# Order of the first pair's maximum exchange and the output-weight split in the start-up of the first attention, on the tensor and vector queues

A Trainium2 kernel in raw Bass, reviewed for correctness before it was run.

## The reference

~~~python
import numpy as np
import jax
import jax.numpy as jnp
def _softmax(x, axis=-1):
    return jax.nn.softmax(x, axis=axis)
def _gelu(x):
    return jax.nn.gelu(x, approximate=True)
def _silu(x):
    return jax.nn.silu(x)
def _sigmoid(x):
    return jax.nn.sigmoid(x)
def _layernorm(x, axis=-1, eps=1e-05):
    m = jnp.mean(x, axis=axis, keepdims=True)
    v = jnp.var(x, axis=axis, keepdims=True)
    return (x - m) / jnp.sqrt(v + eps)
def _scatter_add(tgt, idx, src, axis=0):
    return tgt.at[idx].add(src)
def _segment_sum(src, seg, n):
    return jax.ops.segment_sum(src, seg, n)
kernel_name = 'mk_seq_postln_d2_jaxref_r8_9afc93'
def setup_inputs(seed: int=0):
    np.random.seed(seed)
    _w = jnp.asarray
    def _L0_attn_setup():
        import jax, jax.numpy as jnp
        import numpy as np
        NUM_HEADS = 16
        HIDDEN = 256
        HEAD_DIM = HIDDEN // NUM_HEADS
        ROTARY_DIM = HEAD_DIM // 4
        ROPE_BASE = 10000.0
        def _rope_angles(seq_len, dtype=jnp.float32):
            inv_freq = 1.0 / ROPE_BASE ** (jnp.arange(0, ROTARY_DIM, 2, dtype=dtype) / ROTARY_DIM)
            t = jnp.arange(seq_len, dtype=dtype)
            freqs = jnp.einsum('s,d->sd', t, inv_freq)
            emb = jnp.concatenate([freqs, freqs], axis=-1)
            return (jnp.cos(emb), jnp.sin(emb))
        def _rotate_half(x):
            x1, x2 = jnp.split(x, 2, axis=-1)
            return jnp.concatenate([-x2, x1], axis=-1)
        key = jax.random.key(seed)
        k1, k2, k3 = jax.random.split(key, 3)
        B, S = (2, 256)
        scale_qkv = 1.0 / np.sqrt(HIDDEN)
        return {'hidden_states': jax.random.normal(k1, (B, S, HIDDEN), dtype=jnp.float32), 'w_qkv': jax.random.normal(k2, (HIDDEN, 3 * HIDDEN), dtype=jnp.float32) * scale_qkv, 'b_qkv': jnp.zeros((3 * HIDDEN,), dtype=jnp.float32), 'w_out': jax.random.normal(k3, (HIDDEN, HIDDEN), dtype=jnp.float32) * scale_qkv, 'b_out': jnp.zeros((HIDDEN,), dtype=jnp.float32)}
    _L0_attn_in = _L0_attn_setup()
    def _L0_ffn_setup():
        import jax, jax.numpy as jnp
        import numpy as np
        import math
        B, S, D = (2, 256, 256)
        P = 4
        PW = 2
        L = 2
        STD = 0.02
        EPS = 1e-05
        def _layer_norm(x, g, b):
            m = jnp.mean(x, axis=-1, keepdims=True)
            v = jnp.mean(jnp.square(x - m), axis=-1, keepdims=True)
            return (x - m) * jax.lax.rsqrt(v + EPS) * g + b
        key = jax.random.key(seed)
        ks = jax.random.split(key, 16)
        n = lambda k, shape: jax.random.normal(k, shape, dtype=jnp.float32) * STD
        inp = {'x': jax.random.normal(ks[0], (B, S, D), dtype=jnp.float32), 'amp_w': n(ks[1], (D, D)), 'amp_b': jnp.zeros((D,), jnp.float32), 'ph_w': n(ks[2], (D, D)), 'ph_b': jnp.zeros((D,), jnp.float32), 'ent_w': n(ks[3], (L, D, P * D)), 'ent_b': jnp.zeros((L, P * D), jnp.float32), 'ent_pw': n(ks[4], (L, P * D, D)), 'ent_pb': jnp.zeros((L, D), jnp.float32), 'path_w': n(ks[5], (L, PW, D, D)), 'path_b': jnp.zeros((L, PW, D), jnp.float32), 'phase': jax.random.normal(ks[6], (L, PW, D), dtype=jnp.float32), 'ln3_g': jnp.ones((L, D), jnp.float32), 'ln3_b': jnp.zeros((L, D), jnp.float32), 'ln4_g': jnp.ones((L, D), jnp.float32), 'ln4_b': jnp.zeros((L, D), jnp.float32)}
        return inp
    _L0_ffn_in = _L0_ffn_setup()
    def _L1_attn_setup():
        import jax, jax.numpy as jnp
        import numpy as np
        B, T, C, H = (4, 512, 256, 16)
        Dh = C // H
        def _feature_map(x):
            return jax.nn.elu(x) + 1.0
        key = jax.random.key(seed)
        ks = jax.random.split(key, 7)
        s = 0.02
        return {'x': jax.random.normal(ks[0], (B, T, C), dtype=jnp.float32), 'cos': jax.random.uniform(ks[1], (T, Dh), dtype=jnp.float32), 'sin': jax.random.uniform(ks[2], (T, Dh), dtype=jnp.float32), 'Wq': jax.random.normal(ks[3], (C, C), dtype=jnp.float32) * s, 'Wk': jax.random.normal(ks[4], (C, C), dtype=jnp.float32) * s, 'Wv': jax.random.normal(ks[5], (C, C), dtype=jnp.float32) * s, 'Wo': jax.random.normal(ks[6], (C, C), dtype=jnp.float32) * s}
    _L1_attn_in = _L1_attn_setup()
    def _L1_ffn_setup():
        import jax, jax.numpy as jnp
        import numpy as np
        N_BLOCKS = 6
        DIM = 256
        HIDDEN = 4 * DIM
        LN_EPS = 1e-05
        W_SCALE = 0.02
        def _block(x, w1, b1, w2, b2):
            h = jax.nn.gelu(jnp.einsum('bsd,hd->bsh', x, w1) + b1, approximate=False)
            return jnp.einsum('bsh,dh->bsd', h, w2) + b2 + x
        def _layernorm(x, g, b):
            mu = jnp.mean(x, axis=-1, keepdims=True)
            var = jnp.mean(jnp.square(x - mu), axis=-1, keepdims=True)
            return (x - mu) * jax.lax.rsqrt(var + LN_EPS) * g + b
        key = jax.random.key(seed)
        ks = jax.random.split(key, 4)
        x = jax.random.normal(ks[0], (4, 256, DIM), dtype=jnp.float32)
        W1 = jax.random.normal(ks[1], (N_BLOCKS, HIDDEN, DIM), dtype=jnp.float32) * W_SCALE
        B1 = jnp.zeros((N_BLOCKS, HIDDEN), dtype=jnp.float32)
        W2 = jax.random.normal(ks[2], (N_BLOCKS, DIM, HIDDEN), dtype=jnp.float32) * W_SCALE
        B2 = jnp.zeros((N_BLOCKS, DIM), dtype=jnp.float32)
        LN_G = jnp.ones((N_BLOCKS - 1, DIM), dtype=jnp.float32)
        LN_B = jnp.zeros((N_BLOCKS - 1, DIM), dtype=jnp.float32)
        return {'x': x, 'W1': W1, 'B1': B1, 'W2': W2, 'B2': B2, 'LN_G': LN_G, 'LN_B': LN_B}
    _L1_ffn_in = _L1_ffn_setup()
    _d = {'L0_attn_hidden_states': _L0_attn_in['hidden_states'], 'L0_attn_w_qkv': _L0_attn_in['w_qkv'], 'L0_attn_b_qkv': _L0_attn_in['b_qkv'], 'L0_attn_w_out': _L0_attn_in['w_out'], 'L0_attn_b_out': _L0_attn_in['b_out'], 'L0_ffn_amp_w': _L0_ffn_in['amp_w'], 'L0_ffn_amp_b': _L0_ffn_in['amp_b'], 'L0_ffn_ph_w': _L0_ffn_in['ph_w'], 'L0_ffn_ph_b': _L0_ffn_in['ph_b'], 'L0_ffn_ent_w': _L0_ffn_in['ent_w'], 'L0_ffn_ent_b': _L0_ffn_in['ent_b'], 'L0_ffn_ent_pw': _L0_ffn_in['ent_pw'], 'L0_ffn_ent_pb': _L0_ffn_in['ent_pb'], 'L0_ffn_path_w': _L0_ffn_in['path_w'], 'L0_ffn_path_b': _L0_ffn_in['path_b'], 'L0_ffn_phase': _L0_ffn_in['phase'], 'L0_ffn_ln3_g': _L0_ffn_in['ln3_g'], 'L0_ffn_ln3_b': _L0_ffn_in['ln3_b'], 'L0_ffn_ln4_g': _L0_ffn_in['ln4_g'], 'L0_ffn_ln4_b': _L0_ffn_in['ln4_b'], 'L1_attn_cos': _L1_attn_in['cos'], 'L1_attn_sin': _L1_attn_in['sin'], 'L1_attn_Wq': _L1_attn_in['Wq'], 'L1_attn_Wk': _L1_attn_in['Wk'], 'L1_attn_Wv': _L1_attn_in['Wv'], 'L1_attn_Wo': _L1_attn_in['Wo'], 'L1_ffn_W1': _L1_ffn_in['W1'], 'L1_ffn_B1': _L1_ffn_in['B1'], 'L1_ffn_W2': _L1_ffn_in['W2'], 'L1_ffn_B2': _L1_ffn_in['B2'], 'L1_ffn_LN_G': _L1_ffn_in['LN_G'], 'L1_ffn_LN_B': _L1_ffn_in['LN_B']}
    _x0 = _d['L0_attn_hidden_states']
    _d['L0_attn_hidden_states'] = jax.random.normal(jax.random.fold_in(jax.random.key(seed), 1), (4, 512, 256), dtype=_x0.dtype)
    del _x0
    return _d
def reference(L0_attn_hidden_states, L0_attn_w_qkv, L0_attn_b_qkv, L0_attn_w_out, L0_attn_b_out, L0_ffn_amp_w, L0_ffn_amp_b, L0_ffn_ph_w, L0_ffn_ph_b, L0_ffn_ent_w, L0_ffn_ent_b, L0_ffn_ent_pw, L0_ffn_ent_pb, L0_ffn_path_w, L0_ffn_path_b, L0_ffn_phase, L0_ffn_ln3_g, L0_ffn_ln3_b, L0_ffn_ln4_g, L0_ffn_ln4_b, L1_attn_cos, L1_attn_sin, L1_attn_Wq, L1_attn_Wk, L1_attn_Wv, L1_attn_Wo, L1_ffn_W1, L1_ffn_B1, L1_ffn_W2, L1_ffn_B2, L1_ffn_LN_G, L1_ffn_LN_B):
    def _L0_attn_ref(hidden_states, w_qkv, b_qkv, w_out, b_out):
        import jax, jax.numpy as jnp
        import numpy as np
        NUM_HEADS = 16
        HIDDEN = 256
        HEAD_DIM = HIDDEN // NUM_HEADS
        ROTARY_DIM = HEAD_DIM // 4
        ROPE_BASE = 10000.0
        def _rope_angles(seq_len, dtype=jnp.float32):
            inv_freq = 1.0 / ROPE_BASE ** (jnp.arange(0, ROTARY_DIM, 2, dtype=dtype) / ROTARY_DIM)
            t = jnp.arange(seq_len, dtype=dtype)
            freqs = jnp.einsum('s,d->sd', t, inv_freq)
            emb = jnp.concatenate([freqs, freqs], axis=-1)
            return (jnp.cos(emb), jnp.sin(emb))
        def _rotate_half(x):
            x1, x2 = jnp.split(x, 2, axis=-1)
            return jnp.concatenate([-x2, x1], axis=-1)
        B, S, H = hidden_states.shape
        qkv = jnp.einsum('bsh,hf->bsf', hidden_states, w_qkv) + b_qkv
        qkv = qkv.reshape(B, S, NUM_HEADS, 3 * HEAD_DIM)
        q = jnp.transpose(qkv[..., :HEAD_DIM], (0, 2, 1, 3))
        k = jnp.transpose(qkv[..., HEAD_DIM:2 * HEAD_DIM], (0, 2, 1, 3))
        v = jnp.transpose(qkv[..., 2 * HEAD_DIM:], (0, 2, 1, 3))
        cos, sin = _rope_angles(S, q.dtype)
        q_rot, q_pass = (q[..., :ROTARY_DIM], q[..., ROTARY_DIM:])
        k_rot, k_pass = (k[..., :ROTARY_DIM], k[..., ROTARY_DIM:])
        q_rot = q_rot * cos + _rotate_half(q_rot) * sin
        k_rot = k_rot * cos + _rotate_half(k_rot) * sin
        q = jnp.concatenate([q_rot, q_pass], axis=-1)
        k = jnp.concatenate([k_rot, k_pass], axis=-1)
        scores = jnp.einsum('bhqd,bhkd->bhqk', q, k)
        causal = jnp.tril(jnp.ones((S, S), dtype=bool))
        scores = jnp.where(causal, scores, jnp.float32(-jnp.inf).astype(scores.dtype))
        probs = jax.nn.softmax(scores, axis=-1)
        attn = jnp.einsum('bhqk,bhkd->bhqd', probs, v)
        attn = jnp.transpose(attn, (0, 2, 1, 3)).reshape(B, S, H)
        return jnp.einsum('bsh,hf->bsf', attn, w_out) + b_out
    def _L0_ffn_ref(x, amp_w, amp_b, ph_w, ph_b, ent_w, ent_b, ent_pw, ent_pb, path_w, path_b, phase, ln3_g, ln3_b, ln4_g, ln4_b):
        import jax, jax.numpy as jnp
        import numpy as np
        import math
        B, S, D = (2, 256, 256)
        P = 4
        PW = 2
        L = 2
        STD = 0.02
        EPS = 1e-05
        def _layer_norm(x, g, b):
            m = jnp.mean(x, axis=-1, keepdims=True)
            v = jnp.mean(jnp.square(x - m), axis=-1, keepdims=True)
            return (x - m) * jax.lax.rsqrt(v + EPS) * g + b
        amp = jax.nn.sigmoid(x @ amp_w + amp_b)
        ph = jnp.tanh(x @ ph_w + ph_b) * math.pi
        h = (jnp.cos(ph) + jnp.sin(ph)) * amp
        for l in range(L):
            e = h @ ent_w[l] + ent_b[l]
            ent = e @ ent_pw[l] + ent_pb[l]
            h = _layer_norm(h + ent, ln3_g[l], ln3_b[l])
            t = jnp.einsum('bsd,pdf->pbsf', h, path_w[l]) + path_b[l][:, None, None, :]
            mod = jnp.cos(phase[l]) + jnp.sin(phase[l])
            interf = jnp.sum(t * mod[:, None, None, :], axis=0)
            h = _layer_norm(h + interf, ln4_g[l], ln4_b[l])
        return h
    def _L1_attn_ref(x, cos, sin, Wq, Wk, Wv, Wo):
        import jax, jax.numpy as jnp
        import numpy as np
        B, T, C, H = (4, 512, 256, 16)
        Dh = C // H
        def _feature_map(x):
            return jax.nn.elu(x) + 1.0
        b, t, c = x.shape
        h, dh = (H, c // H)
        def proj(W):
            y = jnp.einsum('btc,oc->bto', x, W)
            return y.reshape(b, t, h, dh).transpose(0, 2, 1, 3)
        q = _feature_map(proj(Wq))
        k = _feature_map(proj(Wk))
        v = proj(Wv)
        kv = jnp.einsum('bhtd,bhte->bhde', k, v)
        z = 1.0 / (jnp.einsum('bhtd,bhd->bht', q, k.sum(axis=2)) + 1e-06)
        out = jnp.einsum('bhtd,bhde,bht->bhte', q, kv, z)
        out = out.transpose(0, 2, 1, 3).reshape(b, t, c)
        return jnp.einsum('btc,oc->bto', out, Wo)
    def _L1_ffn_ref(x, W1, B1, W2, B2, LN_G, LN_B):
        import jax, jax.numpy as jnp
        import numpy as np
        N_BLOCKS = 6
        DIM = 256
        HIDDEN = 4 * DIM
        LN_EPS = 1e-05
        W_SCALE = 0.02
        def _block(x, w1, b1, w2, b2):
            h = jax.nn.gelu(jnp.einsum('bsd,hd->bsh', x, w1) + b1, approximate=False)
            return jnp.einsum('bsh,dh->bsd', h, w2) + b2 + x
        def _layernorm(x, g, b):
            mu = jnp.mean(x, axis=-1, keepdims=True)
            var = jnp.mean(jnp.square(x - mu), axis=-1, keepdims=True)
            return (x - mu) * jax.lax.rsqrt(var + LN_EPS) * g + b
        for i in range(N_BLOCKS):
            x = _block(x, W1[i], B1[i], W2[i], B2[i])
            if i < N_BLOCKS - 1:
                x = _layernorm(x, LN_G[i], LN_B[i])
        return x
    x = L0_attn_hidden_states
    x = _layernorm(x + _L0_attn_ref(x, L0_attn_w_qkv, L0_attn_b_qkv, L0_attn_w_out, L0_attn_b_out), axis=-1)
    x = _layernorm(x + _L0_ffn_ref(x, L0_ffn_amp_w, L0_ffn_amp_b, L0_ffn_ph_w, L0_ffn_ph_b, L0_ffn_ent_w, L0_ffn_ent_b, L0_ffn_ent_pw, L0_ffn_ent_pb, L0_ffn_path_w, L0_ffn_path_b, L0_ffn_phase, L0_ffn_ln3_g, L0_ffn_ln3_b, L0_ffn_ln4_g, L0_ffn_ln4_b), axis=-1)
    x = _layernorm(x + _L1_attn_ref(x, L1_attn_cos, L1_attn_sin, L1_attn_Wq, L1_attn_Wk, L1_attn_Wv, L1_attn_Wo), axis=-1)
    x = _layernorm(x + _L1_ffn_ref(x, L1_ffn_W1, L1_ffn_B1, L1_ffn_W2, L1_ffn_B2, L1_ffn_LN_G, L1_ffn_LN_B), axis=-1)
    return x
_drawn_inputs = setup_inputs
def setup_inputs(seed=0):
    import zlib
    import numpy as np
    out = dict(_drawn_inputs(seed))
    spreads = {'L0_attn_b_qkv': (0.0, 0.1),
     'L0_attn_b_out': (0.0, 0.1),
     'L0_ffn_amp_b': (0.0, 0.1),
     'L0_ffn_ph_b': (0.0, 0.1),
     'L0_ffn_ent_b': (0.0, 0.1),
     'L0_ffn_ent_pb': (0.0, 0.1),
     'L0_ffn_path_b': (0.0, 0.1),
     'L0_ffn_ln3_g': (1.0, 0.2),
     'L0_ffn_ln3_b': (0.0, 0.1),
     'L0_ffn_ln4_g': (1.0, 0.2),
     'L0_ffn_ln4_b': (0.0, 0.1),
     'L1_ffn_B1': (0.0, 0.1),
     'L1_ffn_B2': (0.0, 0.1),
     'L1_ffn_LN_G': (1.0, 0.2),
     'L1_ffn_LN_B': (0.0, 0.1)}
    factors = {}
    for name, (base, spread) in spreads.items():
        noise = np.random.default_rng([zlib.crc32(name.encode()), seed]).standard_normal(out[name].shape)
        drawn = base * np.exp(spread * noise) if base else spread * noise
        out[name] = jnp.asarray(drawn.astype(out[name].dtype))
    for name, factor in factors.items():
        out[name] = (out[name] * factor).astype(out[name].dtype)
    return out
~~~

## The kernel before

This version passed the check below.

Parts that the change does not touch are left out, as marked.

~~~python
from contextlib import ExitStack
import numpy as np
import concourse.bass as bass
from concourse import mybir
ALU = mybir.AluOpType
ACT = mybir.ActivationFunctionType
F32 = mybir.dt.float32
F32R = mybir.dt.float32r
I32 = mybir.dt.int32
P = 128
B, S, D = 4, 512, 256
RT = S // P
KC = D // P
NT = B * RT
H, DH = 16, 16
PAIRS = H // 2
SLOT = 64
STAGES = 4
M0 = 1024
MC0 = M0 // P
BLOCKS = 6
HID = 1024
FC = HID // P
EPS = 1e-5
MASKED = -1e30
ROUND_MAGIC = 1.5 * 2.0 ** 23
TWO_PI = (6.28125, float(np.float32(2 * np.pi - 6.28125)),
          float(2 * np.pi - 6.28125 - np.float64(np.float32(2 * np.pi - 6.28125))))
PI_F32 = float(np.float32(np.pi))
G_COL = 4 + 2 * MC0 + BLOCKS * FC
B_COL = G_COL + (BLOCKS - 1) * KC
SG_COL = B_COL + (BLOCKS - 1) * KC
SB_COL = SG_COL + (STAGES - 1) * KC
BIAS_COLS = SB_COL + (STAGES - 1) * KC
STAGE_ORDER = (1, 3, 0, 2)
# ... lines 36 to 45 left out
RSQRT_MAGIC = 0x5F1FFFF9
STEP_2 = (0.703952253, 2.38924456)
STEP_3 = 0.375
VAR_FACTOR = 1.0 / (STEP_2[0] * STEP_3) ** 2
# ... lines 50 to 120 left out
def sb(stack, nc, name, shape, dt=F32):
    return stack.enter_context(nc.sbuf_tensor(name, shape, dt))
# ... lines 123 to 127 left out
def sems(stack, nc, names, of=""):
    return {n: stack.enter_context(nc.semaphore(of + n)) for n in names.split()}
def build(nc, A, out):
    g = Shared()
    top = ExitStack()
    with top:
        g.ps = top.enter_context(nc.psum_tensor("ps", [P, 8, 512], F32))
# ... lines 135 to 161 left out
        g.x3_dram = nc.dram_tensor("x3_kept", (B, S, D), F32, kind="Internal").ap()
# ... lines 163 to 188 left out
J_ORDER = (0, 3, 1, 2)
WORK_AT = ((0, 0, "stack", (1, 0)), (0, 1, "x_T", 0), (0, 2, "stack", (1, 1)),
# ... lines 191 to 197 left out
HIGH_AT = {(0, 0): (1, 1), (0, 2): (1, 2), (1, 1): (1, 3), (3, 2): (2, 0), (4, 0): (2, 1), (4, 3): (2, 2),
           (5, 2): (2, 3), (7, 2): (3, 0)}
LOW_AT = {(0, 1): (1, 1), (0, 3): (1, 2), (1, 2): (1, 3), (3, 3): (2, 0), (4, 1): (2, 1), (5, 0): (2, 2),
          (5, 3): (2, 3), (7, 3): (3, 0)}
FIRST_AT = ((2, 0, "bias", 0),)
LAST_AT = ((3, 1, "entangle", (0, 0)), (4, 0, "entangle", (0, 1)), (4, 1, "constant", 0),
           (4, 2, "entangle", (1, 0)), (5, 0, "entangle", (1, 1)), (5, 1, "constant", 1),
           (5, 3, "offset", 1), (6, 0, "offset", 3), (6, 1, "offset", 2))
MATRIX_AT = {1: 0, 0: 1, 3: 2, 2: 3}
MATRIX_NUMBER = {1: 1, 3: 2, 0: 3, 2: 4}
VALUES_AT = {(0, 3): ((1, 0), (1, 1)), (1, 0): ((1, 2),), (1, 1): ((1, 3),),
             (4, 3): ((2, 0), (2, 1)), (5, 0): ((2, 2),), (5, 2): ((2, 3),)}
PREVIOUS = ("att_T", "out", "next_T")
# ... lines 211 to 238 left out
class Uses:
    def __init__(self, before, per_entry, after):
        self.before, self.after = before, after
        self.lists = {when: per_entry(when) for when in ("first", "loop", "last")}
    def number(self, i, when, key):
        if when == "before":
            return self.before.index(key) + 1
        if when == "first":
            return len(self.before) + self.lists["first"].index(key) + 1
        start = len(self.before) + len(self.lists["first"])
        if when == "after":
            return start + (B - 2) * len(self.lists["loop"]) + len(self.lists["last"]) + self.after.index(key) + 1
        return (i - 1) * len(self.lists["loop"]) + start + self.lists[when].index(key) + 1
WORK = Uses([], lambda when: list(work_table(when).values()), [])
EXCHANGE = Uses([("neg", 0)], exchange_list, [("group", -1)])
def attention0(nc, A, g, top):
    ps, ident, ident_r, xn = g.ps, g.ident, g.ident_r, g.xn
    x_in, x_res = g.hs[:, 0, :, :], g.hs[:, 1, :, :]
    GROUPS = H // 4
    UH = H // 2
    UC = 3 * D // 2
    UP = UH // 2
    COLS = [S - P * i for i in range(RT)]
    OFF = [sum(COLS[:i]) for i in range(RT)]
# ... lines 263 to 296 left out
    mod_dram = nc.dram_tensor("wave_mod", (4 * D,), F32, kind="Internal").ap()
# ... lines 298 to 326 left out
    HEADS_DONE = WORK.number(B - 2, "loop", ("project", (3, RT - 1))) if B > 2 else 0
# ... lines 328 to 331 left out
    def _(sp):
# ... lines 333 to 376 left out
        def entry(i, when):
# ... lines 378 to 380 left out
            for p in range(PAIRS):
# ... lines 382 to 386 left out
                if p == 5 and when == "last":
                    sp.wait_ge(s["p_work"], WORK.number(i, when, ("entangle", (0, 1))))
                    for n, name in enumerate(("L1_attn_Wq", "L1_attn_Wk", "L1_attn_Wv", "L1_attn_Wo")):
                        sp.dma_start(raw_l1[:, n, :, :], A[name + "_T"].rearrange("(c p) n -> p c n", p=P)
                                     ).then_inc(s["l1_in"], 16)
        max_row(-1, "before", 0)
        entries(sp, entry)
    @block.gpsimd
    def _(pool):
# ... lines 396 to 400 left out
        def rotate(i, when, half, t):
            n = tile_number(i, half, t)
            if when == "before":
                pool.wait_ge(s["first_v"], n + 1)
            else:
# ... lines 406 to 464 left out
        for t in range(RT):
            rotate(-1, "before", 2, t)
            values(2, t)
        for t in range(RT):
            rotate(-1, "before", 3, t)
        stack_low(-1, 3, 0)
        pool.wait_ge(s["const_in"], 32)
# ... lines 472 to 475 left out
    def _(act):
# ... lines 477 to 534 left out
        MATRIX_HIGH_AT = {(4, 1): 1, (4, 3): 3, (5, 0): 0, (5, 2): 2}
# ... lines 536 to 613 left out
    def _(pe):
        pe.wait_ge(s["ident_in"], 16)
        def max_pass(i, p, t, unit_at):
            if p % UP == 0:
                if unit_at[1] == "before":
                    pe.wait_ge(s["first_copied"], 2 * (t + 1))
                else:
# ... lines 621 to 671 left out
            for p in range(UP):
                mm = pe.transpose(bank[:, p * P:(p + 1) * P].bitcast(F32R),
                                  heads[:, 2 * p:2 * p + 2, :].rearrange("p a b -> p (a b)"), ident_r[:, :])
            return mm
        def project_out(bank, half):
            for t in (2 * half, 2 * half + 1):
                n = 0
                for c in range(KC):
                    for x, w in ((att_h, wout_h), (att_h, wout_l), (att_l, wout_h)):
                        mm = pe.matmul(bank[:, (t % 2) * D:(t % 2 + 1) * D],
                                       x[:, c, t * P:(t + 1) * P], w[:, c, :], start=(n == 0), stop=(n == 5))
                        n += 1
            return mm
        def use_work(i, when, kind, arg):
            wait(pe, s["work_read"], WORK.number(i, when, (kind, arg)))
            if kind == "project":
                mm = project(work, *arg)
            elif kind == "stack":
                pe.wait_ge(s["stack_low"], tile_number(i, *arg) + 1)
                mm = turn_stack(work, k_stack)
            elif kind == "out":
                mm = project_out(work, arg)
            elif kind == "bias":
                pe.wait_ge(s["small_in"], 96 + 16 * 2 * (STAGES - 1))
                mm = pe.transpose(work[:, 0:BIAS_COLS], bias_rows[:, :], ident[0:BIAS_COLS, 0:BIAS_COLS])
            elif kind in ("entangle", "constant"):
                l = arg[0] if kind == "entangle" else arg
                if l:
                    pe.wait_ge(s["ent_in"], 48)
                else:
                    pe.wait_ge(g.pre["w1_in"], 16)
                    pe.wait_ge(g.pre["w2_in"], 16)
                pe.wait_ge(s["v_bias"], 1)
                for m in range(MC0):
                    col = 4 + l * MC0 + m
                    if kind == "entangle":
                        lhsT = ent_t[l][m][:, arg[1] * P:(arg[1] + 1) * P]
                    else:
                        lhsT = g.bias_col[:, col:col + 1].broadcast_to([P, P])
                    mm = pe.matmul(work[:, 0:D], lhsT, raw_pw[l][:, m, :], start=(m == 0), stop=(m == MC0 - 1))
            elif kind == "offset":
                pe.wait_ge(s["v_matrix"], MATRIX_NUMBER[arg])
                for c in range(KC):
                    col = SB_COL + (arg - 1) * KC + c
                    mm = pe.matmul(work[:, 0:D], g.bias_col[:, col:col + 1].broadcast_to([P, P]),
                                   raw_path[:, MATRIX_AT[arg], c, :], start=(c == 0), stop=(c == KC - 1))
            else:
                if kind == "x_T":
                    pe.wait_ge(s["x_in"], 16 * (i + 2))
                    src = x_in
                elif kind == "att_T":
                    pe.wait_ge(s["ex_read"], EXCHANGE.number(i, when, ("group", -1)) + 1)
                    src = att
                else:
                    pe.wait_ge(s["v_norm"], i + 1)
                    src = xn[:, 0, :, :]
                for t in range(RT):
                    mm = pe.transpose(work[:, t * P:(t + 1) * P], src[:, t, arg * P:(arg + 1) * P], ident[:, :])
            mm.then_inc(s["p_work"], 1)
            if kind == "stack":
                pe.wait_ge(s["ex_read"], EXCHANGE.number(i, when, (kind, arg)))
                mm = turn_stack(exchange, q_stack)
                mm.then_inc(s["p_ex"], 1)
        def entry(i, when):
            table = work_table(when)
            for p in range(PAIRS):
                for r in range(RT):
                    if p + 2 < PAIRS:
                        max_pass(i, p + 2, r, (i, when))
                    elif when != "last":
                        max_pass(i + 1, p + 2 - PAIRS, r, (i, when))
                    score_pass(i, p, r)
                    if p % 2 and r >= 2:
                        value_pass(i, p // 2, r - 2)
                    elif p % 2 == 0 and r < 2 and p:
                        value_pass(i, p // 2 - 1, r + 2)
                    elif p == 0 and r < 2 and when != "first":
                        value_pass(i - 1, GROUPS - 1, r + 2)
                    if r == 1 and (p < PAIRS - 1 or when != "last"):
                        max_rows(i, when, p + 1, i * PAIRS + p + 1)
                    if (p, r) in table:
                        use_work(i, when, *table[p, r])
                    if group_at(p, r, when):
                        transpose_outputs(i, when, p // 2 - 1)
        def first_project(half, t, bank):
            project(ps[:, bank, :], half, t).then_inc(s["first_p"], 1)
        def first_stack(t):
            pe.wait_ge(s["stack_low"], t + 1)
            for bank, heads in zip(first_banks[t], stacks[t % 2][::-1]):
                mm = turn_stack(ps[:, bank, :], heads)
            mm.then_inc(s["first_s"], 1)
        pe.wait_ge(s["x_in"], 16)
        for c in range(KC):
            for t in range(RT):
                mm = pe.transpose(ps[:, c, t * P:(t + 1) * P], x_in[:, t, c * P:(c + 1) * P], ident[:, :])
            mm.then_inc(s["first_T"], 1)
        pe.wait_ge(s["v_xT"], 1)
        pe.wait_ge(s["wsplit_l"], 1)
        for t in range(RT):
            first_project(2, t, 2 + t)
        pe.wait_ge(s["const_v"], 1)
        first_stack(0)
        pe.wait_ge(s["wsplit_l"], 2)
        first_project(3, 0, 6)
        pe.wait_ge(s["first_v"], 2)
        first_stack(1)
        first_project(3, 1, 7)
        pe.wait_ge(s["first_v"], 4)
        first_stack(2)
        max_pass(0, 0, 0, (-1, "before"))
        pe.wait_ge(s["first_copied"], 4)
        first_stack(3)
        max_pass(0, 0, 1, (-1, "before"))
        pe.wait_ge(s["first_copied"], 6)
        first_project(3, 2, 4)
        max_pass(0, 0, 2, (-1, "before"))
        first_project(3, 3, 5)
        max_pass(0, 0, 3, (-1, "before"))
        for t in range(RT):
            max_pass(0, 1, t, (-1, "before"))
            if t == 1:
                pe.wait_ge(s["first_v"], 8)
                max_rows(-1, "before", 0, 0)
        pe.wait_ge(s["wsplit_l"], 3)
        pe.wait_ge(s["g_ones"], 1)
        entries(pe, entry)
        for r in range(2, RT):
            value_pass(B - 1, GROUPS - 1, r)
        def turn_tail(src, bank):
            for c in range(KC):
                for t in range(RT):
                    mm = pe.transpose(ps[:, bank + c, t * P:(t + 1) * P], src[:, t, c * P:(c + 1) * P], ident[:, :])
                mm.then_inc(s["p_tail"], 1)
        pe.wait_ge(s["work_read"], WORK.number(B - 1, "last", ("next_T", KC - 1)) + 1)
        pe.wait_ge(s["a_exp"], 2 * B * PAIRS * RT)
        pe.wait_ge(s["a_gate_h"], 1)
        pe.wait_ge(s["v_gate_l"], 1)
        gate_product(pe, g, 0)
        gate_product(pe, g, 1)
        transpose_outputs(B - 1, "after", GROUPS - 1)
        gate_product(pe, g, 2)
        pe.wait_ge(s["ex_read"], EXCHANGE.number(B, "after", ("group", -1)) + 1)
        turn_tail(att, 0)
        gate_product(pe, g, 3)
        gate_product(pe, g, 4)
        gate_product(pe, g, 5)
        pe.wait_ge(s["v_tail"], KC)
        for half in range(2):
            project_out(ps[:, 2 + half, :], half).then_inc(s["p_tail"], 1)
        for n in range(6, 10):
            gate_product(pe, g, n)
        pe.wait_ge(s["v_norm"], B + 1)
        turn_tail(xn[:, 0, :, :], 2)
        gate_product(pe, g, 10)
        gate_product(pe, g, 11)
    @block.vector
    def _(v):
        chain = Chain(v, s["v_chain"])
        for name in ("work_read", "ex_read", "a_out", "v_norm", "g_x1"):
            v.sem_inc(s[name], 1)
        v.sem_inc(s["v_max"], 2)
        v.sem_inc(s["v_neg"], 2)
        v.wait_ge(s["phase_in"], 16)
        phase, turn, sin_half, sin_full = (wave_phase[:, n, :] for n in range(4))
        chain.step(v.tensor_scalar(sin_half, phase, float(1 / (2 * np.pi)), ROUND_MAGIC, ALU.mult, ALU.add))
        chain.settle()
        chain.step(v.tensor_scalar(sin_full, sin_half, ROUND_MAGIC, None, ALU.subtract))
        chain.settle()
        before = phase
        for c in TWO_PI:
            chain.step(v.scalar_tensor_tensor(turn, sin_full, -c, before, ALU.mult, ALU.add))
            chain.settle()
            before = turn
        v.tensor_scalar(turn, turn, PI_F32, -PI_F32, ALU.min, ALU.max).then_inc(s["v_turn"], 1)
        v.wait_ge(s["ident_in"], 16)
        v.tensor_copy(ident_r[:, :], ident[:, :]).then_inc(s["const_v"], 1)
        v.memset(neg_max[:, :].bitcast(F32), 0.0)
        for pair in stacks:
            for heads in pair:
                ins = v.memset(heads[:, :, 3 * DH:SLOT].bitcast(F32), 0.0)
        chain.step(ins)
        chain.settle()
        for _, heads in stacks:
            ins = v.memset(heads[:, :, 3 * DH:3 * DH + 1].bitcast(F32), 1.0)
        ins.then_inc(s["mask_v"], 1)
        def maximum(i, p, t):
            if t == 0:
                v.wait_ge(s["v_neg"], i * PAIRS + p + 1)
            for o in range(2):
                v.wait_ge(s["p_max"], (i * PAIRS + p) * 2 * RT + 2 * t + o + 1)
                v.tensor_tensor_reduce(
                    ps[:, o, 0:(t + 1) * P], ps[:, o, 0:(t + 1) * P], q_mask[:, S - (t + 1) * P:S],
                    1.0, MASKED, ALU.add, ALU.max,
                    top_score[:, p % 2, o * RT + t:o * RT + t + 1]).then_inc(s["v_max"], 1)
        def negate(i, p):
            v.wait_ge(s["v_max"], (i * PAIRS + p + 1) * 2 * RT + 2)
            v.tensor_scalar(neg_max[:, 0:2 * RT], top_score[:, p % 2, :], -1.0, None,
                            ALU.mult).then_inc(s["v_neg"], 1)
        def take_rows(i, when, key, pair, half):
            v.wait_ge(s["p_ex"], EXCHANGE.number(i, when, ("neg", key)))
            wait(v, s[f"m_row{pair}"], 32 * half)
            v.tensor_copy(neg_rows[:, pair, :], ps[0:2 * RT, 7, 0:P]).then_inc(s["ex_read"], 1)
        def take_outputs(i, when, q):
            v.wait_ge(s["p_ex"], EXCHANGE.number(i, when, ("group", q if when != "after" else -1)))
            o = exchange.rearrange("p (t h d) -> p t h d", t=RT, h=4)
            chain.step(v.reciprocal(inv[:, :, :], o[:, :, :, DH]))
            chain.settle()
            q = q % GROUPS
            v.tensor_tensor(
                att[:, :, 4 * q * DH:4 * (q + 1) * DH].rearrange("p t (h d) -> p t h d", h=4),
                o[:, :, :, 0:DH], bcast(inv[:, :, :], 3, [P, RT, 4, DH]), ALU.mult).then_inc(s["ex_read"], 1)
        def low(i, when, kind, c):
            b = i + 1 if kind == "x_T" else i - 1
            v.wait_ge(s[{"x_T": "a_xT", "att_T": "a_attT", "next_T": "a_nT"}[kind]], KC * b + c + 1)
            if kind == "x_T":
                high, dst = x_h[:, c, :], x_l[:, c, :]
            elif kind == "att_T":
                high, dst = att_h[:, c, :], att_l[:, c, :]
            else:
                high, dst = g.xT_h[:, b, c, :], g.xT_l[:, b, c, :]
            v.tensor_tensor(dst, work, high.bitcast(F32), ALU.subtract).then_inc(s["work_read"], 1)
            if kind == "x_T" and c == KC - 1:
                v.sem_inc(s["v_xT"], 1)
        def take_work(i, when, kind, arg):
            v.wait_ge(s["p_work"], WORK.number(i, when, (kind, arg)))
            if kind == "project":
                half, t = arg
                u, n = half % 2, tile_number(i, half, t)
                wait(v, s["stack_low"], n - RT + 1)
                wait(v, s["g_val"], n - RT + 1)
                v.tensor_tensor(qkv[:, t, :], work[:, 0:UC], b_qkv[:, u * UC:(u + 1) * UC], ALU.add
                                ).then_inc(s["work_read"], 1)
            elif kind == "bias":
                v.tensor_copy(g.bias_col[:, :], work[:, 0:BIAS_COLS]).then_inc(s["work_read"], 1)
                v.sem_inc(s["v_bias"], 1)
            elif kind == "entangle":
                l, c = arg
                chain.settle()
                v.tensor_copy(raw_path[:, 2 * l + 1, c, :], work[:, 0:D]).then_inc(s["work_read"], 1)
                if c:
                    v.wait_ge(s["work_read"], WORK.number(i, when, (kind, arg)) + 1)
# ... lines 913 to 955 left out
            chain.settle()
            for n in (0, 2):
                ins = v.tensor_tensor(raw_path[:, n, :, :], raw_path[:, n, :, :], raw_path[:, n + 1, :, :], ALU.add)
            chain.step(ins)
            yield
            chain.settle()
            add_identity(0)
            add_identity(2)
            yield
            v.wait_ge(s["gate_in"], 32)
            v.wait_ge(s["a_gate_h"], 1)
            v.wait_ge(s["work_read"], WORK.number(B - 1, "last", ("stack", (1, RT - 1))) + 1)
            v.wait_ge(s["ex_read"], EXCHANGE.number(B - 1, "last", ("stack", (1, RT - 1))) + 1)
            v.tensor_tensor(g.gate_l, raw_gate, g.gate_h.bitcast(F32), ALU.subtract).then_inc(s["v_gate_l"], 1)
            yield
            v.wait_ge(s["wave_rows_in"], 32)
            chain.step(v.tensor_tensor(g.stage_c[:, :, :], g.stage_c[:, :, :], mod, ALU.mult))
            yield
            chain.settle()
            for n in (0, 2):
                ins = v.tensor_tensor(g.stage_c[:, n, :], g.stage_c[:, n, :], g.stage_c[:, n + 1, :], ALU.add)
            chain.step(ins)
            yield
            for st in MATRIX_NUMBER:
                matrix_low(st)
                yield
        def normalise(i, when):
            if when == "after":
                v.wait_ge(s["v_tail"], 2 * KC)
            else:
                v.wait_ge(s["work_read"], WORK.number(i, when, ("out", 1)) + 1)
            yield from layernorm_steps(v, chain, g.lnw, g.rsum, xn[:, 0, :, :], s["v_norm"],
                                       (s["g_x1"], i))
        PREPARE_AT = ((1, 2), (1, 3), (2, 0), (2, 1), (2, 2), (2, 3), (3, 2), (3, 3), (4, 0), (5, 1), (5, 3), (6, 1),
                      (6, 3))
        def entry(i, when):
            table = work_table(when)
            slots = [(p, r) for p in range(PAIRS) for r in range(RT)]
            norm = iter(())
            work_ahead = prepare()
            for n, (p, r) in enumerate(slots):
                if p + 2 < PAIRS:
                    maximum(i, p + 2, r)
                elif when != "last":
                    maximum(i + 1, p + 2 - PAIRS, r)
                if r == 1 and (p < PAIRS - 1 or when != "last"):
                    q = p + 1
                    take_rows(i, when, q, q % 2, i * (PAIRS // 2) + q // 2)
                kind, arg = table.get(slots[n - 1], (None, None)) if n else (None, None)
                if kind in ("x_T", "att_T", "next_T"):
                    low(i, when, kind, arg)
                kind, arg = table.get((p, r), (None, None))
                if when == "last" and (p, r) in PREPARE_AT:
                    next(work_ahead)
                if kind in ("project", "out", "bias", "entangle", "constant", "offset"):
                    take_work(i, when, kind, arg)
                if group_at(p, r, when):
                    take_outputs(i, when, p // 2 - 1)
                if r == RT - 1:
                    if p + 2 < PAIRS:
                        negate(i, p + 2)
                    elif when != "last":
                        negate(i + 1, p + 2 - PAIRS)
                if (p, r) == (4, 0) and when != "first":
                    norm = normalise(i, when)
                next(norm, None)
                next(norm, None)
            assert next(norm, None) is None
        def weights_low(u):
            cols = slice(u * UC, (u + 1) * UC)
            v.wait_ge(s["wsplit_h"], u + 1)
            v.tensor_tensor(wqkv_l[:, :, cols], raw_qkv[:, :, cols], wqkv_h[:, :, cols].bitcast(F32),
                            ALU.subtract).then_inc(s["wsplit_l"], 1)
        def first_add(half, t, bank):
            n = tile_number(-1, half, t)
            u = half % 2
            v.wait_ge(s["first_p"], n + 1)
            if half == 3:
                v.wait_ge(s["stack_low"], t + 1)
                v.wait_ge(s["g_val"], t + 1)
            v.tensor_tensor(qkv[:, t, :], ps[:, bank, 0:UC], b_qkv[:, u * UC:(u + 1) * UC], ALU.add
                            ).then_inc(s["first_v"], 1)
        def first_low(t):
            v.wait_ge(s["a_stack"], t + 1)
            heads = qkv[:, t, :].rearrange("p (h c d) -> p h c d", h=UH, c=3)
            q_s, k_s = stacks[t % 2]
            v.tensor_tensor(q_s[:, :, DH:2 * DH], heads[:, :, 0, :], q_s[:, :, 0:DH].bitcast(F32), ALU.subtract)
            v.tensor_tensor(k_s[:, :, 2 * DH:3 * DH], heads[:, :, 1, :], k_s[:, :, 0:DH].bitcast(F32),
                            ALU.subtract).then_inc(s["stack_low"], 1)
        v.wait_ge(s["a_sin"], 2)
        chain.step(v.tensor_tensor(turn, sin_half, sin_half, ALU.mult))
        chain.settle()
        chain.step(v.scalar_tensor_tensor(turn, turn, -2.0, sin_full, ALU.mult, ALU.add))
        chain.settle()
        v.tensor_scalar(turn, turn, 1.0, None, ALU.add).then_inc(s["v_mod"], 1)
        for c in range(KC):
            v.wait_ge(s["a_xT"], c + 1)
            ins = v.tensor_tensor(x_l[:, c, :], ps[:, c, :], x_h[:, c, :].bitcast(F32), ALU.subtract)
        ins.then_inc(s["v_xT"], 1)
        weights_low(0)
        v.wait_ge(s["rope_in"], 32)
        first_add(2, 0, 2)
        weights_low(1)
        first_add(2, 1, 3)
        first_low(0)
        first_add(2, 2, 4)
        first_low(1)
        first_add(2, 3, 5)
        first_low(2)
        first_add(3, 0, 6)
        first_low(3)
        first_add(3, 1, 7)
        v.wait_ge(s["const_in"], 32)
        maximum(0, 0, 0)
        maximum(0, 0, 1)
        first_add(3, 2, 4)
        maximum(0, 0, 2)
        first_add(3, 3, 5)
        maximum(0, 0, 3)
        negate(0, 0)
        v.wait_ge(s["wsplit_h"], 3)
        v.tensor_tensor(wout_l[:, :, :], raw_out, wout_h[:, :, :].bitcast(F32),
                        ALU.subtract).then_inc(s["wsplit_l"], 1)
        for t in range(RT):
            maximum(0, 1, t)
            if t == 1:
                take_rows(-1, "before", 0, 0, 0)
        negate(0, 1)
        entries(v, entry)
        take_outputs(B - 1, "after", GROUPS - 1)
        for c in range(KC):
            v.wait_ge(s["a_attT"], KC * (B - 1) + c + 1)
            v.tensor_tensor(att_l[:, c, :], ps[:, c, :], att_h[:, c, :].bitcast(F32), ALU.subtract
                            ).then_inc(s["v_tail"], 1)
        v.wait_ge(s["g_res"], B)
        v.wait_ge(s["v_norm"], B)
        for half in range(2):
            v.wait_ge(s["p_tail"], KC + half + 1)
            v.tensor_tensor(g.rsum[:, 2 * half:2 * half + 2, :], ps[:, 2 + half, :].rearrange("p (b c) -> p b c", c=D),
                            x_res[:, 2 * half:2 * half + 2, :], ALU.add).then_inc(s["v_tail"], 1)
        for _ in normalise(B, "after"):
            pass
        square(v, g, chain, 0)
        for c in range(KC):
            v.wait_ge(s["a_nT"], KC * (B - 1) + c + 1)
            v.tensor_tensor(g.xT_l[:, B - 1, c, :], ps[:, 2 + c, :], g.xT_h[:, B - 1, c, :].bitcast(F32), ALU.subtract
                            ).then_inc(s["v_tail"], 1)
        gated(v, g, chain, 0)
        v.wait_ge(s["a_c"], 1)
        for n in range(2):
            rows = g.stage_c_hl[32:64, n:STAGES:2, :]
            ins = v.tensor_tensor(rows, g.stage_c[32:64, 1 - n:STAGES:2, :], rows.bitcast(F32), ALU.subtract)
        ins.then_inc(g.wave["v_c"], 1)
def gate_bank(g, n):
    return g.ps[:, 4 + n % 4, :]
def gate_product(pe, g, n):
    b, w, m = n // 4, n // 2 % 2, n % 2
    if n >= 4:
        pe.wait_ge(g.first["a_gate"], n - 3)
    k = 0
    for c in range(KC):
        cols = slice(w * D + m * P, w * D + (m + 1) * P)
        for wt, x in ((g.gate_h, g.xT_h), (g.gate_h, g.xT_l), (g.gate_l, g.xT_h)):
            mm = pe.matmul(gate_bank(g, n), wt[:, c, cols], x[:, b, c, :], start=(k == 0), stop=(k == 5))
            k += 1
    mm.then_inc(g.first["p_gate"], 1)
def gate_function(act, g, n):
    b, w, m = n // 4, n // 2 % 2, n % 2
    act.wait_ge(g.first["p_gate"], n + 1)
    act.activation((g.amp, g.tanh)[w][:, b, m, :], gate_bank(g, n), (ACT.Sigmoid, ACT.Tanh)[w],
                   bias=g.bias_col[:, 2 * w + m:2 * w + m + 1]).then_inc(g.first["a_gate"], 1)
def half_angle(act, g, b):
    act.wait_ge(g.first["a_gate"], 4 * (b + 1))
    act.activation(g.half[:, b, :, :], g.tanh[:, b, :, :], ACT.Sin, scale=PI_F32 / 2).then_inc(g.wave["a_trig"], 1)
def whole_angle(act, g, b):
    act.wait_ge(g.wave["a_trig"], 2 * b + 1)
    act.activation(g.tanh[:, b, :, :], g.tanh[:, b, :, :], ACT.Sin, scale=PI_F32).then_inc(g.wave["a_trig"], 1)
def square(v, g, chain, b):
    v.wait_ge(g.wave["a_trig"], 2 * b + 1)
    chain.step(v.scalar_tensor_tensor(g.half[:, b, :, :], g.half[:, b, :, :], -2.0, g.half[:, b, :, :],
                                      ALU.mult, ALU.mult))
def gated(v, g, chain, b):
    v.wait_ge(g.wave["a_trig"], 2 * b + 2)
    chain.settle()
    chain.step(v.tensor_tensor(g.half[:, b, :, :], g.half[:, b, :, :], g.tanh[:, b, :, :], ALU.add))
    chain.settle()
    v.scalar_tensor_tensor(g.amp[:, b, :, :], g.half[:, b, :, :], 1.0, g.amp[:, b, :, :],
                           ALU.add, ALU.mult).then_inc(g.wave["v_h"], 1)
def gated_high(act, g, b):
    act.wait_ge(g.wave["v_h"], b + 1)
    act.activation(g.xT_h[:, b, :, :], g.amp[:, b, :, :], ACT.Copy).then_inc(g.wave["a_hh"], 1)
def gated_low(v, g, b):
    v.wait_ge(g.wave["a_hh"], b + 1)
    v.tensor_tensor(g.xT_l[:, b, :, :], g.amp[:, b, :, :], g.xT_h[:, b, :, :].bitcast(F32), ALU.subtract
                    ).then_inc(g.wave["v_gated"], 1)
def rest(nc, A, g, out):
    ps, ident, xn, hs, block = g.ps, g.ident, g.xn, g.hs, g.block
    first, wave, second, feed = g.first, g.wave, g.second, g.feed
    amp, tanh, half = g.amp, g.tanh, g.half
    END = STAGES - 1
    LAST = BLOCKS - 1
    HB = B * FC
    UNITS = KC + RT
    NUM = P + P // DH
    sel = put(nc, "sel", g.early, 16 * D, [P], F32R)
    last_g = put(nc, "last_g", g.early, 16 * D + P, [D])
    q = put(nc, "q", g.probs, 0, [2, KC, S])
    k = put(nc, "k", g.probs, 2 * KC * S, [2, RT, D])
    v1 = put(nc, "v1", g.heads, 0, [2, RT, KC, P + 1])
    ex = put(nc, "ex", g.stage_c_place, 0, [2, S])
    pos = put(nc, "pos", g.small, 0, [2, S])
    att = put(nc, "att1", g.small, 4 * D, [RT, D])
    att_h = put(nc, "att1_h", g.small, 8 * D, [KC, S], F32R)
    att_l = put(nc, "att1_l", g.small, 12 * D, [KC, S], F32R)
    SMALL = 18 * D
    blocks = put(nc, "blocks", g.small, SMALL, [NUM])
    bd = put(nc, "bd", g.small, SMALL + NUM, [KC, NUM])
    z = put(nc, "z", g.small, SMALL + 3 * NUM, [2, KC, P // DH])
    NORM = SMALL + 3 * NUM + 4 * P // DH
    mv = put(nc, "norm_mv", g.small, NORM, [4, RT, 2])
    scale = put(nc, "norm_scale", g.small, NORM + 8 * RT, [4, RT])
    shift = put(nc, "norm_shift", g.small, NORM + 12 * RT, [4, RT])
    var = put(nc, "norm_var", g.small, NORM + 16 * RT, [RT])
    t = put(nc, "norm_t", g.small, NORM + 18 * RT, [RT])
    u = put(nc, "norm_u", g.small, NORM + 20 * RT, [RT])
    scale1, shift1 = g.factors[:, 0, :, :], g.factors[:, 1, :, :]
    even_h = [(g.early, 0), (g.early, 1), (g.early, 2), (g.early, 3), (g.vals, 0), (g.vals, 1), (g.vals, 2), (g.vals, 3)]
    even_l = [(g.vals, 4), (g.vals, 5), (g.early, 8), (g.early, 9), (g.probs, 0), (g.probs, 1), (g.probs, 4), (g.probs, 5)]
    odd_h = [(g.probs, 8), (g.probs, 9), (g.heads + 4 * 2 * RT * KC * (P + 1), 0), (g.small, 8), (g.early, 4), (g.early, 5),
             (g.small, 2), (g.small, 3)]
    odd_l = [(g.vals, 6), (g.vals, 7), (g.early, 6), (g.early, 7), (g.small, 4), (g.small, 5), (g.small, 6), (g.small, 7)]
    G_h, G_l = ([[put(nc, f"G{hl}{n}_{f}", place, at * S, [S], F32R) for f, (place, at) in enumerate(places)]
                 for n, places in enumerate(both)] for hl, both in (("_h", (even_h, odd_h)), ("_l", (even_l, odd_l))))
    G32 = [put(nc, f"G32_{n}", *place, [S]) for n, place in
           enumerate(((g.stage_c_place, 0), (g.stage_c_place, S), (g.small, 0), (g.small, S)))]
    w2_h = [put(nc, f"w2_h{n}", g.heads, n * 2 * D, [2, D], F32R) for n in range(4)]
    w2_l = [put(nc, f"w2_l{n}", g.probs, at * 2 * D, [2, D], F32R) for n, at in enumerate((2, 3, 6, 7))]
    w1_h, w1_l = g.w1_h, g.w1_l
    raw_l1 = g.w2_raw[:, :, :].rearrange("p (n c) d -> p n c d", c=KC)
    w1_in, w2_in, rows_in = g.pre["w1_in"], g.pre["w2_in"], g.pre["rows_in"]
    x3_last = hs[:, (B - 1) % 2, :, :]
    xT32 = hs[:, B % 2, :, :].rearrange("p t d -> p (t d)").rearrange("p (c s) -> p c s", c=KC)
    y_dram = out.rearrange("b (t p) d -> p b t d", p=P)
    x3 = g.x3_dram.rearrange("b (t p) d -> p b t d", p=P)
    TURN = ((0, (0, 3)), (1, (1, 0)), (2, (1, 1)), (3, (1, 2)))
    def banks(b):
        return [ps[:, 2 * b + k // 2, (k % 2) * D:(k % 2 + 1) * D] for k in range(RT)]
# ... lines 1203 to 1206 left out
    NORMS = [("stage", st, b) for st in range(STAGES) for b in range(B) if (st, b) < (END, 2)]
    NORMS += [("sum", 0), ("stage", END, 2), ("sum", 1), ("stage", END, 3), ("sum", 2), ("sum", 3)]
    NORMS += [("next", b) for b in range(B)]
    ON_VECTOR = [("stage", 0, 0), ("stage", END, 0), ("sum", 0), ("sum", 1), ("next", 2), ("next", 3)]
    ON_GPSIMD = [key for key in NORMS if key not in ON_VECTOR]
# ... lines 1212 to 1221 left out
    UNIT = (*range(KC, UNITS), *range(KC))
# ... lines 1223 to 2167 left out
TRANSPOSED = ("L0_ffn_ent_w", "L1_attn_Wq", "L1_attn_Wk", "L1_attn_Wv", "L1_attn_Wo", "L1_ffn_W1", "L1_ffn_W2")
UNUSED = ("L1_attn_cos", "L1_attn_sin")
# ... lines 2170 to 2192 left out
def kernel(**inputs):
# ... lines 2194 to 2197 left out
    A = {name: nc.dram_tensor(name, a.shape, mybir.dt.from_np(a.dtype), kind="ExternalInput").ap()
         for name, a in arrays.items()}
    out = nc.dram_tensor("out", (B, S, D), F32, kind="ExternalOutput").ap()
# ... lines 2201 to 2204 left out
~~~

## The change

Before the per-entry loop starts, the negated row maxima of pair 0 are turned through bank 7, copied to `neg_rows` and sent by DMA to where the first score pass needs them. The change moves that turn and copy one tile earlier, directly after the first tile of pair 1's maximum pass. The vector engine's split of the output weights moves behind them. The DMA of the maxima can then start sooner and hide behind the split and the other three tiles of pair 1.

~~~diff
--- before.py
+++ after.py
@@ -788,9 +788,9 @@
         first_project(3, 3, 5)
         max_pass(0, 0, 3, (-1, "before"))
         for t in range(RT):
             max_pass(0, 1, t, (-1, "before"))
-            if t == 1:
+            if t == 0:
                 pe.wait_ge(s["first_v"], 8)
                 max_rows(-1, "before", 0, 0)
         pe.wait_ge(s["wsplit_l"], 3)
         pe.wait_ge(s["g_ones"], 1)
@@ -1072,15 +1072,15 @@
         maximum(0, 0, 2)
         first_add(3, 3, 5)
         maximum(0, 0, 3)
         negate(0, 0)
+        maximum(0, 1, 0)
+        take_rows(-1, "before", 0, 0, 0)
         v.wait_ge(s["wsplit_h"], 3)
         v.tensor_tensor(wout_l[:, :, :], raw_out, wout_h[:, :, :].bitcast(F32),
                         ALU.subtract).then_inc(s["wsplit_l"], 1)
-        for t in range(RT):
+        for t in range(1, RT):
             maximum(0, 1, t)
-            if t == 1:
-                take_rows(-1, "before", 0, 0, 0)
         negate(0, 1)
         entries(v, entry)
         take_outputs(B - 1, "after", GROUPS - 1)
         for c in range(KC):
~~~

## The check

The check is the build for the chip, then a run in the instruction-level simulator with its race detector on. The run must end, and the outputs must be finite and agree with the reference within bounds. The ways it can end:

A. it passes
B. a data race: two accesses to the same memory (SBUF, PSUM or DRAM) that nothing orders, a PSUM bank conflict among them
C. a semaphore race: a wait that different increments can meet, or an increment or clear that is not ordered with a wait and can change what the wait sees
D. deadlock or hang: instructions wait on each other for ever, whether the build finds the cycle, the simulator stops, or the run times out
E. NaN or inf turns up in an output or on the way
F. wrong values: finite, but they differ from the reference by more than the check allows
G. a read of memory that was never written or still holds another tile's data, or an access out of bounds
H. the build refuses the kernel: no space, an operand or instruction that the hardware rules do not allow, or a check of the builder such as low-precision accumulation
I. the chip stops the program with an error

## The review, before the run

Riskiest first: can the two queues still meet?

**Tensor against vector order.** The tensor queue now runs `max_pass(0, 1, 0)`, the wait `first_v` >= 8, `max_rows(-1, "before", 0, 0)`, then `max_pass(0, 1, 1..3)`. The vector queue runs `negate(0, 0)`, `maximum(0, 1, 0)`, `take_rows`, the `wout_l` split, then `maximum(0, 1, 1..3)`. Both sides moved the exchange from after t=1 to after t=0, so they agree.
- `maximum(0, 1, 0)` waits `v_neg` >= 2, which the initial increment of 2 already meets. It then waits `p_max` >= 9 and 10. Both come from `max_pass(0, 1, 0)`, which sits before `max_rows` on the tensor queue.
- `max_rows` needs the negated maxima. `negate(0, 0)` raises `v_neg` to 3 and comes before `maximum(0, 1, 0)`, so the turn depends on no later vector work.
- All eight `first_add` calls precede `maximum(0, 0, 3)`, so `first_v` reaches 8 in time.
- `take_rows` waits `p_ex` >= 1. `EXCHANGE.number` of ("neg", 0) is 1, and the initial `ex_read` of 1 covers the first use of the bank. `m_row0` is asked for 0.
- `max_pass(0, 1, 1)` reuses banks 0 and 1 after the `v_max` of tile 0, issued before `take_rows`. No cycle.

**Bank 7.** Its previous content is `first_project(3, 1, 7)`, read by `first_add(3, 1, 7)`. The wait `first_v` >= 8 still stands before the turn. While `take_rows` reads bank 7, the tensor engine can only go on to banks 0 and 1. The Trainium skill's "PSUM — Partial Sum Buffer" page makes a collision a matter of shared bank and quadrant, so different banks are safe.

**neg_max.** It is a single buffer. `negate(0, 1)` overwrites it after the tensor engine has read it. The `p_ex` wait in `take_rows` still precedes `negate(0, 1)` on the vector queue.

**top_score.** `maximum(0, 1, 0)` writes half 1 while `negate(0, 0)` reads half 0. Disjoint.

**neg_rows and the row DMA.** `take_rows` raises `ex_read` to 2 as before, and `max_row(-1, "before", 0)` on the sync queue follows. `max_pass(0, 0, 3)` waits `first_copied` >= 8, so every first stack copy is ordered before the DMA through `p_max`, `v_max`, `v_neg`, `p_ex` and `ex_read`. Pair 0's maximum passes are also complete, since `negate(0, 0)` waits for all of them. Later passes in this stretch use pair 1.

**Output weight split.** `wout_l` is now written later. Its reader, `project_out`, comes after the tensor queue's `wsplit_l` >= 3, which still stands before `entries(pe, entry)`. Waiting later for `wsplit_h` >= 3 cannot add a cycle unless the scalar engine needed something that the exchange delays. The exchange itself needs nothing from the split.

**Least trusted place.** `ex_read` = 2 formerly implied that `raw_out` had been read; now it does not. A sync-queue DMA at the head of `entry(0, "first")` that overwrote `raw_out` on that implied order alone would race. The placement of `raw_out` and those lines are left out. Score results need the tensor queue past `wsplit_l` >= 3, and the next pair's `ex_read` comes after the split, so the window is short and a hidden reliance is unlikely.

**Counts.** Increments of `p_ex`, `ex_read`, `v_max`, `v_neg` and `wsplit_l` are unchanged in number. Tiles 0 and 1..3 together still make four `maximum(0, 1, t)`. `ex_read` and `wsplit_l` get the same vector increments here as before.

**Numerics, shapes, build.** The same instructions run on the same operands.

A 93%, B 3%, C 1%, D 1.5%, E 0.3%, F 0.5%, G 0.3%, H 0.2%, I 0.2%.

Forecast: A

## The result

The version passed the check.

## An earlier try

An earlier version of this change failed with a data race:

~~~text
RaceCondition: Single-core race (core 0)
WRITE(probs_81) without proper synchronization with prior op READ(probs_81) which is DVE instruction #72, but this WRITE is only synchronized with DVE instructions through #71.
Prior Instruction I-4410 : DVE TensorTensor wait:S[wsplit_h]>=3 out=[dt.float32r@wout_l_86_set:[[512, 128], [1, 512]]] in=[dt.float32@probs_81_set+1536:[[5120, 128], [1, 512]], dt.float32@wout_h_85_set:[[512, 128], [1, 512]]] op=AluOpType.subtract  update:S[wsplit_l]++1
Current Instruction I-920 : ACT Activation wait:S[p_score]>=2 out=[dt.float32@probs_81_set+1280:[[5120, 128], [1, 512]]] in=[dt.float32@ps_set+1536:[[4096, 128], [1, 512]], 0, 1, 0] func=ActivationFunctionType.Exp  update:S[a_exp]++1
~~~

From that version to this one:

~~~diff
--- before.py
+++ after.py
@@ -668,19 +668,18 @@
                                    w[:, c, u * UC:(u + 1) * UC], start=(n == 0), stop=(n == 5))
                     n += 1
             return mm
         def turn_stack(bank, heads):
             for p in range(UP):
                 mm = pe.transpose(bank[:, p * P:(p + 1) * P].bitcast(F32R),
                                   heads[:, 2 * p:2 * p + 2, :].rearrange("p a b -> p (a b)"), ident_r[:, :])
             return mm
         def project_out(bank, half):
-            pe.wait_ge(s["wsplit_l"], 3)
             for t in (2 * half, 2 * half + 1):
                 n = 0
                 for c in range(KC):
                     for x, w in ((att_h, wout_h), (att_h, wout_l), (att_l, wout_h)):
                         mm = pe.matmul(bank[:, (t % 2) * D:(t % 2 + 1) * D],
                                        x[:, c, t * P:(t + 1) * P], w[:, c, :], start=(n == 0), stop=(n == 5))
                         n += 1
             return mm
         def use_work(i, when, kind, arg):
@@ -787,18 +786,19 @@
         first_project(3, 2, 4)
         max_pass(0, 0, 2, (-1, "before"))
         first_project(3, 3, 5)
         max_pass(0, 0, 3, (-1, "before"))
         for t in range(RT):
             max_pass(0, 1, t, (-1, "before"))
             if t == 0:
                 pe.wait_ge(s["first_v"], 8)
                 max_rows(-1, "before", 0, 0)
+        pe.wait_ge(s["wsplit_l"], 3)
         pe.wait_ge(s["g_ones"], 1)
         entries(pe, entry)
         for r in range(2, RT):
             value_pass(B - 1, GROUPS - 1, r)
         def turn_tail(src, bank):
             for c in range(KC):
                 for t in range(RT):
                     mm = pe.transpose(ps[:, bank + c, t * P:(t + 1) * P], src[:, t, c * P:(c + 1) * P], ident[:, :])
                 mm.then_inc(s["p_tail"], 1)
@@ -1067,24 +1067,25 @@
         first_add(3, 1, 7)
         v.wait_ge(s["const_in"], 32)
         maximum(0, 0, 0)
         maximum(0, 0, 1)
         first_add(3, 2, 4)
         maximum(0, 0, 2)
         first_add(3, 3, 5)
         maximum(0, 0, 3)
         negate(0, 0)
+        maximum(0, 1, 0)
         take_rows(-1, "before", 0, 0, 0)
-        for t in range(RT):
-            maximum(0, 1, t)
         v.wait_ge(s["wsplit_h"], 3)
         v.tensor_tensor(wout_l[:, :, :], raw_out, wout_h[:, :, :].bitcast(F32),
                         ALU.subtract).then_inc(s["wsplit_l"], 1)
+        for t in range(1, RT):
+            maximum(0, 1, t)
         negate(0, 1)
         entries(v, entry)
         take_outputs(B - 1, "after", GROUPS - 1)
         for c in range(KC):
             v.wait_ge(s["a_attT"], KC * (B - 1) + c + 1)
             v.tensor_tensor(att_l[:, c, :], ps[:, c, :], att_h[:, c, :].bitcast(F32), ALU.subtract
                             ).then_inc(s["v_tail"], 1)
         v.wait_ge(s["g_res"], B)
         v.wait_ge(s["v_norm"], B)
~~~

## Which parts matter

Each of these was run through the same check:

- the change without its part at lines 792 to 792 (from `if t == 1:`) of the kernel before: passed the check
- the change without its part at lines 1076 to 1076 (from `v.wait_ge(s["wsplit_h"], 3)`) of the kernel before: deadlocked ("DeadlockException: Deadlock detected! / simulate(): machine quiescent with 53 timeline(s) still parked — deadlock: /   core 0 I-133: parked on SemWait { wait: SyncWait { sync_type: semaphore, id: 187, ant_name: Some("ex_read"), wait_mode: sem_ge_imm, wait_value: Some(2), wait_reg: None }, receive_overhead_ns: 0 }")
- the change without its part at lines 1079 to 1082 (from `for t in range(RT):`) of the kernel before: failed with a data race ("PsumBankConflict: PSUM bank conflict (core 0): DVE READ(ps) and the earlier PE WRITE(ps) both use PSUM bank 0, partitions 0-31, and nothing orders them: the earlier instruction is PE instruction #100 and engine DVE is only synchronized with PE instructions through #99. Two engines may not access one 2048-byte PSUM bank within the same 32-partition quadrant at the same time, reads included and whether or not their bytes overlap (here partitions 0-127 on PE and 0-127 on DVE): the bank is one single-ported RAM per partition and the hardware does not arbitra")

## Why

**The two queues meet in the same order.** On the tensor queue, `max_pass(0, 1, 0)` now precedes `max_rows(-1, "before", 0, 0)`. On the vector queue, `negate(0, 0)` and `maximum(0, 1, 0)` precede `take_rows`.
- `maximum(0, 1, 0)` waits `p_max` >= (0 + 1) * 8 + 0 + 0 + 1 = 9, then 10. Both come from `max_pass(0, 1, 0)`, which stands before the turn.
- `take_rows` waits `p_ex` >= 1.
- The turn needs `first_v` >= 8, and all eight `first_add` calls stand before `maximum(0, 0, 3)`.

The tensor half of the edit is not needed for correctness. With `if t == 1:` kept there and the vector edit in place, the check passed. The vector queue has issued `maximum(0, 1, 0)` before it waits in `take_rows`, so the tensor queue can run tile 1 and then turn the maxima.

**Each tile must be reduced exactly once.** The change splits one loop of four into one call plus `for t in range(1, RT):`. Two runs show both ways to get that wrong.

- *Old loop kept beside the inserted lines:* a PSUM conflict on bank 0. In that version the vector queue runs `maximum(0, 1, 0)`, `take_rows`, the split, then `maximum(0, 1, 0)` again. The second call waits `p_max` >= 9, which is already met. The first call's `v_max` has meanwhile freed the banks for tile 1, so nothing holds the tensor engine's write back from the repeated read. The message fits: the vector engine is synchronized "through #99" while the write is #100. That the reported read is this one has not been counted out.
- *Inserted lines missing:* a deadlock. After `negate(0, 0)` the vector queue goes to the split and then to `maximum(0, 1, 1)`, which waits `p_max` >= 11. `take_rows(-1, "before", 0, 0, 0)` is gone from the code, and so is its increment. It is the vector increment that takes `ex_read` from its initial 1 to 2. A wait for `ex_read` >= 2 is one of the 53 parked timelines. The message does not print that instruction's queue.

**The split's read of `raw_out`.** This is the subtle place. The earlier try's message shows that `raw_out` lies in `probs` storage: the split reads `probs_81_set+1536`, and the scalar engine's `Exp`, waiting on `p_score`, writes `probs_81_set+1280` as the second access. The wait `wsplit_l` >= 3 therefore does two jobs. It orders `project_out` after the write of `wout_l`, and it orders the first probabilities after the read of `raw_out`. The earlier try moved it into `project_out`, which keeps only the first job, and the race followed.

In the passing version `pe.wait_ge(s["wsplit_l"], 3)` stands before `entries(pe, entry)`. Every score matmul in the loop follows it, and `Exp` follows the score matmul through `p_score`.

Between the two versions the split also moved in front of `maximum(0, 1, 1)` to `maximum(0, 1, 3)`. A tensor wait on their `v_max` would then cover the split as well, since the vector queue runs in order. The waits inside `max_pass` are left out. Whether either repair alone removes the race was not run.

**Bank 7 and the rest.** `take_rows` reads bank 7 after the `first_v` >= 8 wait. If `max_pass` waits for the `v_max` of the tile before, as the initial increment of 2 suggests, the tensor queue can go on beyond that turn only to tile 1 in banks 0 and 1 until the vector queue has left `take_rows`. `negate(0, 1)` waits `v_max` >= 18, which is two initial increments plus sixteen reductions. That count holds only with one reduction per tile and bank.

No run above shows a time for either version, so any gain is not settled.

## On a chip

No chip run is shown. The Trainium skill's "PSUM — Partial Sum Buffer" page says the hardware does not arbitrate two engines on one bank and quadrant, so the chip relies on the same `p_max`, `v_max` and `p_ex` waits that the simulator accepted. Whether the row DMA really starts early enough to help rests on nothing shown.

## The review in hindsight

The forecast was right. The deciding steps were the paired reading of the two queues and the remark that `wsplit_l` >= 3 "still stands before `entries(pe, entry)`". The runs with parts left out agree with its count of four `maximum(0, 1, t)` calls and its statement that `take_rows` raises `ex_read` to 2.

It also picked the right data as least trusted: `raw_out`, overwritten after the split moved behind the exchange. It guessed "A sync-queue DMA" as the writer. The earlier try shows the scalar engine's `Exp` into `probs` instead. The placement of `raw_out` is left out above, so that is no fault. The start of its last sentence there, "Score results need the tensor queue past `wsplit_l` >= 3", names an order that protects against the real writer as well.

One small weakness is that it closed this place with "a hidden reliance is unlikely". It could have said that the wait guards the read of `raw_out` as well as the write of `wout_l`.

## What to carry to other kernels

When a wait is moved closer to its obvious reader, list what else it orders: here one `wsplit_l` wait also kept the next owner of the input buffer's storage from overwriting it, and a try that moved it, with the split behind all of pair 1's reductions, had a data race. When a loop is split so that one trip is hoisted, count that each trip still runs exactly once. A repeated trip passes a semaphore wait that is already met and can read a PSUM bank under a new write, and a missing trip can leave waiters parked.
